# A change to a kernel

A Trainium2 kernel in raw Bass. Each change is traced through the code before it is run; then its result is given, and at the end why.

## The inputs

From the reference program:

~~~python
kernel_name = 'mk_xattn_seq_d1_seqx_r4_a8b0ba'
_drawn_inputs = setup_inputs
def setup_inputs(seed: int=0):
    np.random.seed(seed)
    _w = jnp.asarray
    def _rec_inputs():
        import jax
        import jax.numpy as jnp
        _rk = jax.random.key(seed)
        x = -0.0003929 + 0.9999 * jax.random.normal(jax.random.fold_in(_rk, 1), (1, 2048, 256), jnp.float32)
        _lenS = 2048 - jax.random.randint(jax.random.fold_in(_rk, 7), (1,), 0, max(1, 2048 // 4) + 1, jnp.int32)
        _lenS2 = 1601 - jax.random.randint(jax.random.fold_in(_rk, 8), (1,), 0, max(1, 1601 // 4) + 1, jnp.int32)
        _ctx_1024P = jax.random.normal(jax.random.fold_in(_rk, 11), (1, 16, 256), jnp.float32)
        _ctx_1024c = jax.random.dirichlet(jax.random.fold_in(_rk, 511), 0.3 * jnp.ones((16,), jnp.float32), (1, 1601))
        _ctx_1024t = jnp.einsum('bsk,bkd->bsd', _ctx_1024c, _ctx_1024P)
        _ctx_1024t = _ctx_1024t * jax.lax.rsqrt(jnp.mean(jnp.square(_ctx_1024t)) + 1e-12) * 0.953939
        ctx_1024 = 0.000227908 + 0.99994 * (_ctx_1024t + 0.3 * jax.random.normal(jax.random.fold_in(_rk, 611), (1, 1601, 256), jnp.float32))
        itok_BxS_0_255 = jax.random.randint(jax.random.fold_in(_rk, 12), (1, 2048), 0, 64, jnp.int32)
        return (x, ctx_1024, itok_BxS_0_255)
    x, ctx_1024, itok_BxS_0_255 = _rec_inputs()
    def _L0_xattn_setup():
        import jax, jax.numpy as jnp
        import numpy as np
        import math
        EPS_RMS = 1.1920929e-07
        EPS_DEN = 1e-06
        def rmsnorm(x, gamma):
            ms = jnp.mean(x * x, axis=-1, keepdims=True)
            return x * jax.lax.rsqrt(ms + EPS_RMS) * gamma
        key = jax.random.key(seed)
        ks = jax.random.split(key, 8)
        B, T, K, D = (4, 1024, 64, 256)
        x_tokens = jax.random.normal(ks[0], (B, T, D), dtype=jnp.float32)
        ctx = jax.random.normal(ks[1], (B, K, D), dtype=jnp.float32)
        idx = jnp.sort(jax.random.randint(ks[2], (B, T), 0, K), axis=-1)
        s = 1.0 / math.sqrt(D)
        Wq = jax.random.normal(ks[3], (D, D), dtype=jnp.float32) * s
        Wk = jax.random.normal(ks[4], (D, D), dtype=jnp.float32) * s
        Wv = jax.random.normal(ks[5], (D, D), dtype=jnp.float32) * s
        Wo = jax.random.normal(ks[6], (D, D), dtype=jnp.float32) * s
        return {'x_tokens': x_tokens, 'ctx': ctx, 'ctx_index_per_token': idx, 'gamma_q': jnp.ones((D,), jnp.float32), 'gamma_kv': jnp.ones((D,), jnp.float32), 'Wq': Wq, 'Wk': Wk, 'Wv': Wv, 'Wo': Wo}
    _L0_xattn_all = _L0_xattn_setup()
    _L0_xattn_in = {k: v for k, v in _L0_xattn_all.items() if k in ('gamma_q', 'gamma_kv', 'Wq', 'Wk', 'Wv', 'Wo')}
    del _L0_xattn_all
    return {'x': x, 'ctx_1024': ctx_1024, 'itok_BxS_0_255': itok_BxS_0_255, 'L0_xattn_gamma_q': _L0_xattn_in['gamma_q'], 'L0_xattn_gamma_kv': _L0_xattn_in['gamma_kv'], 'L0_xattn_Wq': _L0_xattn_in['Wq'], 'L0_xattn_Wk': _L0_xattn_in['Wk'], 'L0_xattn_Wv': _L0_xattn_in['Wv'], 'L0_xattn_Wo': _L0_xattn_in['Wo']}
def setup_inputs(seed=0):
    import zlib
    import numpy as np
    out = dict(_drawn_inputs(seed))
    spreads = {'L0_xattn_gamma_q': (1.0, 0.2), 'L0_xattn_gamma_kv': (1.0, 0.2)}
    factors = {}
    for name, (base, spread) in spreads.items():
        noise = np.random.default_rng([zlib.crc32(name.encode()), seed]).standard_normal(out[name].shape)
        drawn = base * np.exp(spread * noise) if base else spread * noise
        out[name] = jnp.asarray(drawn.astype(out[name].dtype))
    for name, factor in factors.items():
        out[name] = (out[name] * factor).astype(out[name].dtype)
    return out
~~~

## The kernel

This version passes the check below. Parts that the changes do not touch are left out, as marked.

~~~python
from contextlib import ExitStack
import numpy as np
import concourse.bass as bass
from concourse import mybir
F32 = mybir.dt.float32
F32R = mybir.dt.float32r
I32 = mybir.dt.int32
ALU = mybir.AluOpType
ACT = mybir.ActivationFunctionType
AX_X = mybir.AxisListType.X
P = 128
EPS_RMS = 1.1920929e-07
EPS_DEN = 1e-06
HEADS = 16
NEIGHBOURS = 3
KEYS = 1601
HALF = P // 2
BLOCKS = -(-(KEYS + 1) // HALF)
ALIAS = BLOCKS * HALF - 1
ROWS = BLOCKS * HALF + 2
def local_attention(nc, x, x_t, ctx, ctx_t, index_row, index_cols, gamma_q, gamma_kv, wq_t, wkv_t, wo_t, y):
    T, D = x.shape
    HD = D // HEADS
    C = D // P
    PAIR = 2 * P
    PAIRS = T // PAIR
    LAST = PAIRS - 1
    ND = NEIGHBOURS * D
    G = 2 * ND
    NH = 2 * NEIGHBOURS * HEADS
    BOUND = EPS_DEN * HD
    SQUARE_SCALE = (BOUND / D) ** 0.5
    with ExitStack() as stack:
        def sb(name, shape, dt=F32):
            return stack.enter_context(nc.sbuf_tensor(name, shape, dt))
        def sem(name):
            return stack.enter_context(nc.semaphore(name))
        wq = sb("wq", [P, C, D])
        wkv = sb("wkv", [P, C, 2 * D])
        wo = sb("wo", [P, C, D])
# ... lines 41 to 46 stand in the diff
        key_half = sb("key_half", [P, 1])
        key = sb("key", [P, 1])
        off_centre = sb("off_centre", [P, T // P])
        reach_part = sb("reach_part", [P, 1])
        reach_max = sb("reach_max", [1, 1])
        beyond = sb("beyond", [1, 1], I32)
        cx = sb("cx", [P, NEIGHBOURS, D])
# ... lines 54 to 68 stand in the diff
        bound = sb("bound", [P, T // P])
        onehot = sb("onehot", [P, T], F32R)
        q = sb("q", [P, 2, 2, D])
        prod = sb("prod", [P, G])
# ... lines 73 to 78 left out
        weight_n = sb("weight_n", [P, 2, NH])
        wv = sb("wv", [P, 2, G])
        part = sb("part", [P, 2, D])
# ... lines 82 to 92 stand in the diff
        ps_v = stack.enter_context(nc.psum_tensor("ps_v", [P, G], F32))
        ps_qy = stack.enter_context(nc.psum_tensor("ps_qy", [P, 2, D], F32))
        ps_t = stack.enter_context(nc.psum_tensor("ps_t", [P, C, PAIR], F32))
        in_index_part = sem("in_index_part")
        in_cx = sem("in_cx")
        in_cx_t = sem("in_cx_t")
        in_index = sem("in_index")
        in_index_rest = sem("in_index_rest")
        in_k = sem("in_k")
        in_v = sem("in_v")
        in_q = sem("in_q")
# ... lines 104 to 109 stand in the diff
        key_half_ready = sem("key_half_ready")
        key_ready = sem("key_ready")
        off_centre_ready = sem("off_centre_ready")
        part_max_ready = sem("part_max_ready")
        part_max_turned = sem("part_max_turned")
        max_ready = sem("max_ready")
        beyond_ready = sem("beyond_ready")
        wq_ready = sem("wq_ready")
# ... lines 118 to 132 stand in the diff
        bound_ready = sem("bound_ready")
        k_picked = sem("k_picked")
        v_picked = sem("v_picked")
# ... lines 136 to 143 left out
        v_weighed = sem("v_weighed")
# ... lines 145 to 147 left out
        turned_copied = sem("turned_copied")
        y_ready = sem("y_ready")
# ... lines 150 to 154 left out
        last_turned_copied = [sem("last_turned_copied_0"), sem("last_turned_copied_1")]
        last_y_ready = sem("last_y_ready")
        last_finished = sem("last_finished")
        far_in = sem("far_in")
# ... lines 159 to 190 stand in the diff
        x_t_tiles = x_t.rearrange("(c p) t -> p c t", p=P)
# ... lines 192 to 210 stand in the diff
            sp.dma_start(wq[:], wq_t.rearrange("(c p) n -> p c n", p=P)).then_inc(in_q, 16)
            def load(p):
                if p >= 2:
                    sp.wait_ge(in_x[p % 2], 32 * (p // 2))
                    sp.wait_ge(q_ready, p - 1)
                sp.dma_start(xt[:, p % 2], x_t_tiles[:, :, p * PAIR:(p + 1) * PAIR]).then_inc(in_x[p % 2], 16)
                sp.dma_start(xs[:, 2 * p:2 * p + 2], x_tiles[:, 2 * p:2 * p + 2]).then_inc(in_x[p % 2], 16)
            def store(p):
                sp.wait_ge(finished, p + 1)
                sp.dma_start(y_tiles[:, 2 * p:2 * p + 2], xs[:, 2 * p:2 * p + 2]).then_inc(stored, 16)
            load(0)
            sp.dma_start(wkv[:, :, D:2 * D], wkv_t_tiles[:, :, D:2 * D]).then_inc(in_v, 16)
            load(1)
            sp.dma_start(index_all[:, PAIR:T], index_row[:, PAIR:T].broadcast_to([P, T - PAIR])).then_inc(in_index_rest, 16)
            sp.dma_start(wo[:], wo_t.rearrange("(c p) n -> p c n", p=P)).then_inc(in_o, 16)
# ... lines 226 to 242 stand in the diff
                store(p)
            for a in range(2):
                sp.wait_ge(last_finished, a + 1)
                n = 2 * LAST + a
                sp.dma_start(y_tiles[:, n], xs[:, n]).then_inc(stored, 16)
            sp.wait_ge(stored, 16 * (PAIRS + 1))
        @block.scalar
# ... lines 250 to 282 stand in the diff
                    reach(act, bound_ready, n)
                    nc.scalar.activation(x_sq[:], xs[:, n], ACT.Square, scale=SQUARE_SCALE,
                                         accum_out=bound[:, n:n + 1]).then_inc(bound_ready, 1)
            def copy_q(p):
                act.wait_ge(q_ready, p + 1)
                reach(act, multiplied, p - 1)
                nc.scalar.activation(q[:, p % 2], ps_qy[:], ACT.Copy).then_inc(q_copied, 1)
            def copy_turned(p):
                act.wait_ge(turned, p + 1)
                reach(act, y_ready, p - 1)
                nc.scalar.activation(o_t[:, p % 2], ps_t[:], ACT.Copy).then_inc(turned_copied, 1)
            def copy_y(p):
                act.wait_ge(y_ready, p + 1)
                reach(act, finished, p - 1)
                nc.scalar.activation(y_sb[:, p % 2], ps_qy[:], ACT.Copy).then_inc(y_copied, 1)
            def weigh(p):
                act.wait_ge(scored, 2 * p + 2)
                reach(act, weighed, p)
                nc.scalar.activation(positive[:], score[:, p % 2], ACT.Relu).then_inc(clipped, 1)
# ... lines 302 to 311 stand in the diff
                if 1 <= p <= PAIRS:
                    weigh(p - 1)
                if p >= 4:
                    copy_y(p - 4)
                if 3 <= p <= LAST + 2:
                    copy_turned(p - 3)
                if p + 2 <= LAST:
# ... lines 319 to 359 stand in the diff
            nc.vector.tensor_reduce(reach_part[:], off_centre[:], AX_X, ALU.max,
                                    apply_absolute_value=True).then_inc(part_max_ready, 1)
            dve.wait_ge(key_int_ready, 1)
            nc.vector.tensor_scalar(key_half[:], key_int[:], float(HALF), -float(HALF), ALU.is_ge,
# ... lines 364 to 377 stand in the diff
                dve.wait_ge(in_index_rest, 16)
                dve.wait_ge(in_index, 16)
                nc.vector.memset(far_k[:], 0.0).then_inc(far_cleared, 1)
                nc.vector.memset(far_v[:], 0.0).then_inc(far_cleared, 1)
# ... lines 382 to 396 stand in the diff
                                                ALU.mult).then_inc(far_alias_ready, 1)
                        dve.wait_ge(far_alias_ready, (b - 1) * PAIRS + p + 1)
                        nc.vector.scalar_tensor_tensor(out=far_index[:], in0=pair_index, scalar=KEYS + 1.0,
                                                       in1=far_alias[:], op0=ALU.min, op1=ALU.add).then_inc(far_index_ready, 1)
                        dve.wait_ge(far_index_ready, (b - 1) * PAIRS + p + 1)
                        nc.vector.tensor_scalar(far_onehot[:], far_index[:], far_key[:, 0:1], None,
                                                ALU.is_equal).then_inc(far_onehot_ready, 1)
                        dve.wait_ge(far_picked, (b - 1) * PAIRS + p + 1)
                        for far, ps in ((far_k, ps_k), (far_v, ps_v)):
# ... lines 406 to 420 stand in the diff
                    if p <= LAST:
                        dve.wait_ge(k_picked, p + 1)
                        nc.vector.tensor_tensor(ps_k[:], ps_k[:], far_k[:, p], ALU.add).then_inc(far_k_joined, 1)
                        dve.wait_ge(far_k_joined, p + 1)
                    if p >= 2:
                        dve.wait_ge(v_picked, p - 1)
                        ps = values_bank(p - 2)
                        nc.vector.tensor_tensor(ps[:], ps[:], far_v[:, p - 2], ALU.add).then_inc(far_v_joined, 1)
                        dve.wait_ge(far_v_joined, p - 1)
            def multiply_keys(p):
                dve.wait_ge(k_picked, p + 1)
                dve.wait_ge(q_copied, p + 1)
                reach(dve, scored, 2 * p)
                nc.vector.tensor_tensor(prod[:].rearrange(by_pair, a=2, j=NEIGHBOURS),
                                        ps_k[:].rearrange(by_pair, a=2, j=NEIGHBOURS),
                                        q[:, p % 2].unsqueeze(2).to_broadcast([P, 2, NEIGHBOURS, D]),
                                        ALU.mult).then_inc(multiplied, 1)
            def sum_heads(p, a):
                dve.wait_ge(multiplied, p + 1)
                reach(dve, clipped, p - 1)
                nc.vector.tensor_reduce(score[:, p % 2, a * NH // 2:(a + 1) * NH // 2],
                                        prod[:, a * ND:(a + 1) * ND].rearrange("p (n d) -> p n d", d=HD), AX_X,
                                        ALU.add).then_inc(scored, 1)
            def sum_weights(p):
                dve.wait_ge(weighed, p + 1)
                nc.vector.tensor_reduce(total[:].rearrange("p (a h) -> p a h", a=2),
                                        weight[:].rearrange("p (a j h) -> p a h j", a=2, j=NEIGHBOURS), AX_X,
                                        ALU.add).then_inc(totalled, 1)
            def bound_total(p):
                dve.wait_ge(totalled, p + 1)
                dve.wait_ge(bound_ready, 2 * p + 2)
                nc.vector.scalar_tensor_tensor(out=total_b[:].rearrange("p (a h) -> p a h", a=2),
                                               in0=bound[:, 2 * p:2 * p + 2].unsqueeze(2).to_broadcast([P, 2, HEADS]),
                                               scalar=BOUND * EPS_RMS,
                                               in1=total[:].rearrange("p (a h) -> p a h", a=2), op0=ALU.add,
                                               op1=ALU.max).then_inc(bounded, 1)
            def invert_total(p):
                dve.wait_ge(bounded, p + 1)
                nc.vector.reciprocal(inverse[:], total_b[:]).then_inc(inverted, 1)
            def normalise(p):
                dve.wait_ge(inverted, p + 1)
                reach(dve, v_weighed, 2 * p - 2)
                nc.vector.tensor_tensor(weight_n[:, p % 2].rearrange("p (a j h) -> p a j h", a=2, j=NEIGHBOURS),
                                        weight[:].rearrange("p (a j h) -> p a j h", a=2, j=NEIGHBOURS),
                                        inverse[:].rearrange("p (a h) -> p a h", a=2).unsqueeze(2).to_broadcast([P, 2, NEIGHBOURS, HEADS]),
                                        ALU.mult).then_inc(normalised, 1)
            def weigh_values(p, a):
                dve.wait_ge(normalised, p + 1)
                dve.wait_ge(v_picked, p + 1)
                reach(dve, summed, p - 1)
                nc.vector.tensor_tensor(wv[:, p % 2, a * ND:(a + 1) * ND].rearrange("p (n d) -> p n d", d=HD),
                                        values_bank(p)[:, a * ND:(a + 1) * ND].rearrange("p (n d) -> p n d", d=HD),
                                        weight_n[:, p % 2, a * NH // 2:(a + 1) * NH // 2].unsqueeze(2).to_broadcast([P, NH // 2, HD]),
                                        ALU.mult).then_inc(v_weighed, 1)
            for p in range(PAIRS):
                join_far(p)
                multiply_keys(p)
                sum_heads(p, 0)
                if p >= 1:
# ... lines 480 to 488 stand in the diff
                    weigh_values(p - 2, 0)
                if p >= 1:
                    invert_total(p - 1)
                if p >= 2:
                    weigh_values(p - 2, 1)
# ... lines 494 to 503 stand in the diff
            weigh_values(LAST, 0)
            weigh_values(LAST, 1)
            w = wv[:, LAST % 2].rearrange(by_pair, a=2, j=NEIGHBOURS)
            dve.wait_ge(summed, LAST)
            dve.wait_ge(turned, LAST - 1)
            for a in range(2):
                dve.wait_ge(v_weighed, 2 * LAST + a + 1)
                nc.vector.tensor_tensor(part[:, a], w[:, a, 0], w[:, a, 1], ALU.add).then_inc(last_half_summed, 1)
# ... lines 512 to 524 stand in the diff
            nc.gpsimd.affine_select(out=ident[:], in_=ident[:], compare_op=ALU.not_equal, fill=1.0, base=0,
                                    pattern=[[-1, P]], channel_multiplier=1).then_inc(ident_ready, 1)
            def sum_neighbours(p):
                pool.wait_ge(v_weighed, 2 * p + 2)
                reach(pool, summed, p)
                w = wv[:, p % 2].rearrange(by_pair_pool, a=2, j=NEIGHBOURS)
                nc.gpsimd.tensor_tensor(part[:], w[:, :, 0], w[:, :, 1], ALU.add).then_inc(half_summed, 1)
                pool.wait_ge(half_summed, p + 1)
                reach(pool, turned, p - 1)
                nc.gpsimd.tensor_tensor(o[:, p % 2], part[:], w[:, :, 2], ALU.add).then_inc(summed, 1)
            def add_x(p):
                pool.wait_ge(y_copied, p + 1)
                nc.gpsimd.tensor_tensor(xs[:, 2 * p:2 * p + 2], xs[:, 2 * p:2 * p + 2], y_sb[:, p % 2],
                                        ALU.add).then_inc(finished, 1)
            by_pair_pool = "p (a j d) -> p a j d"
            for p in range(LAST + 2):
                if p < LAST:
                    sum_neighbours(p)
                if p >= 2:
# ... lines 544 to 566 stand in the diff
                pe.wait_ge(in_x[p % 2], 32 * (p // 2 + 1))
                if p == 0:
                    pe.wait_ge(wq_ready, C)
                reach(pe, q_copied, p)
                reach(pe, y_copied, p - 5)
                for a in range(2):
                    for c in range(C):
                        last = nc.tensor.matmul(ps_qy[:, a], xt[:, p % 2, c, a * P:(a + 1) * P], wq[:, c],
                                                start=c == 0, stop=c == C - 1)
                last.then_inc(q_ready, 1)
# ... lines 577 to 589 stand in the diff
                for a in range(2):
                    for c in range(C):
                        last = nc.tensor.transpose(ps_t[:, c, a * P:(a + 1) * P], o[:, p % 2, a, c * P:(c + 1) * P], ident[:])
                last.then_inc(turned, 1)
            def project_out(p):
                pe.wait_ge(turned_copied, p + 1)
                pe.wait_ge(q_copied, min(p + 6, PAIRS))
                reach(pe, y_copied, p)
                if p == 0:
                    pe.wait_ge(in_o, 16)
                for a in range(2):
                    for c in range(C):
# ... lines 602 to 635 stand in the diff
                if p + 1 <= LAST:
                    pick_keys(p + 1)
                if p >= 3:
# ... lines 639 to 659 stand in the diff
                    last = nc.tensor.matmul(last_y[a], o_t[:, LAST % 2, c, a * P:(a + 1) * P], wo[:, c],
                                            start=c == 0, stop=c == C - 1)
                last.then_inc(last_y_ready, 1)
def kernel(x, ctx_1024, itok_BxS_0_255, L0_xattn_gamma_q, L0_xattn_gamma_kv, L0_xattn_Wq, L0_xattn_Wk, L0_xattn_Wv,
# ... lines 664 to 668 left out
    zeros = np.zeros((ROWS - len(ctx) - 2, ctx.shape[1]), ctx.dtype)
    ctx = np.concatenate([zeros[:1], ctx, zeros, ctx[:1]])
    index = np.asarray(itok_BxS_0_255)
    arrays = {
# ... lines 673 to 677 left out
        "index_cols": index.reshape(P, -1),
# ... lines 679 to 692 left out
~~~

## The check

Each version is built for the chip and then run in the instruction-level simulator with its race detector on. The run must end, and the outputs must be finite and agree with the reference within bounds. A version can fail by a data race, a semaphore race, a deadlock, NaN or inf, wrong values, a read of memory that it has not written, or a refusal by the build. The simulator fills memory that was never written with NaN and refuses most reads of bytes that still belong to an earlier tile.

## Change 1, to the kernel above

~~~diff
--- before.py
+++ after.py
@@ -41,6 +41,8 @@
         gq = sb("gq", [P, C])
         gkv = sb("gkv", [P, C])
         ident = sb("ident", [P, P])
+        zeros = sb("zeros", [P, P])
+        zeros_root = sb("zeros_root", [P, 1])
         index_all = sb("index_all", [P, T], I32)
         index_part = sb("index_part", [P, T // P], I32)
         key_int = sb("key_int", [P, 1], I32)
@@ -54,15 +56,14 @@
         cx_sq = sb("cx_sq", [P, D])
         cx_t = sb("cx_t", [P, C, HALF + 2])
         cx_tg = sb("cx_tg", [P, C, NEIGHBOURS, 2, HALF])
+        table = sb("table", [P, 2, ND], F32R)
         sums = sb("sums", [P, NEIGHBOURS])
-        mean = sb("mean", [P, NEIGHBOURS])
+        mean_4th = sb("mean_4th", [P, NEIGHBOURS])
+        half_root = sb("half_root", [P, NEIGHBOURS])
+        half_root_inv = sb("half_root_inv", [P, NEIGHBOURS])
+        ratio = sb("ratio", [P, NEIGHBOURS])
         root = sb("root", [P, NEIGHBOURS])
-        root_inv = sb("root_inv", [P, NEIGHBOURS])
-        ratio = sb("ratio", [P, NEIGHBOURS])
-        root_2 = sb("root_2", [P, NEIGHBOURS])
         rescale = sb("rescale", [P, NEIGHBOURS])
-        scaled = sb("scaled", [P, 2, ND])
-        table = sb("table", [P, 2, ND], F32R)
         xs = sb("xs", [P, T // P, D])
         xt = sb("xt", [P, 2, C, PAIR])
         x_sq = sb("x_sq", [P, D])
@@ -82,11 +83,16 @@
         o = sb("o", [P, 2, 2, D])
         o_t = sb("o_t", [P, 2, C, PAIR])
         y_sb = sb("y_sb", [P, 2, 2, D])
+        far_cx = sb("far_cx", [P, NEIGHBOURS, D])
+        far_cx_t = sb("far_cx_t", [P, C, HALF + 2])
+        far_cx_tg = prod[:, 0:C * NEIGHBOURS * P].rearrange("p (c j a v) -> p c j a v", c=C, j=NEIGHBOURS, a=2)
+        far_table = sb("far_table", [P, 2, ND], F32R)
+        far_rescale = sb("far_rescale", [P, NEIGHBOURS])
         far_key = sb("far_key", [P, 1])
         far_onehot = sb("far_onehot", [P, PAIR], F32R)
         far_alias = sb("far_alias", [P, PAIR])
         far_index = sb("far_index", [P, PAIR])
-        far_start = sb("far_start", [P, 2])
+        far_start = sb("far_start", [P, 1])
         far_k = sb("far_k", [P, PAIRS, G])
         far_v = sb("far_v", [P, PAIRS, G])
         ps_k = stack.enter_context(nc.psum_tensor("ps_k", [P, G], F32))
@@ -104,6 +110,7 @@
         in_o = sem("in_o")
         in_x = [sem("in_x_even"), sem("in_x_odd")]
         stored = sem("stored")
+        zeros_ready = sem("zeros_ready")
         ident_zero = sem("ident_zero")
         ident_ready = sem("ident_ready")
         key_int_ready = sem("key_int_ready")
@@ -118,15 +125,15 @@
         cx_tg_ready = sem("cx_tg_ready")
         rows_squared = sem("rows_squared")
         mean_ready = sem("mean_ready")
+        half_root_ready = sem("half_root_ready")
+        half_root_inv_ready = sem("half_root_inv_ready")
+        ratio_ready = sem("ratio_ready")
         root_ready = sem("root_ready")
-        root_inv_ready = sem("root_inv_ready")
-        ratio_ready = sem("ratio_ready")
-        root_2_ready = sem("root_2_ready")
         rescale_ready = sem("rescale_ready")
-        projected = sem("projected")
-        scaled_ready = sem("scaled_ready")
-        rounded = sem("rounded")
-        table_ready = sem("table_ready")
+        k_table = dict(projected=sem("k_projected"), rounded=sem("k_rounded"), ready=sem("k_table_ready"))
+        v_table = dict(projected=sem("v_projected"), rounded=sem("v_rounded"), ready=sem("v_table_ready"))
+        far_v_table = dict(projected=sem("far_v_projected"), rounded=sem("far_v_rounded"),
+                           ready=sem("far_v_table_ready"))
         onehot_ready = sem("onehot_ready")
         q_ready = sem("q_ready")
         q_copied = sem("q_copied")
@@ -159,32 +166,12 @@
         far_cleared = sem("far_cleared")
         far_key_ready = sem("far_key_ready")
         far_alias_ready = sem("far_alias_ready")
-        far_clamped = sem("far_clamped")
         far_index_ready = sem("far_index_ready")
-        far_cx_tg_ready = sem("far_cx_tg_ready")
-        far_rows_squared = sem("far_rows_squared")
-        far_mean_ready = sem("far_mean_ready")
-        far_root_ready = sem("far_root_ready")
-        far_root_inv_ready = sem("far_root_inv_ready")
-        far_ratio_ready = sem("far_ratio_ready")
-        far_root_2_ready = sem("far_root_2_ready")
-        far_rescale_ready = sem("far_rescale_ready")
-        far_projected = sem("far_projected")
-        far_scaled = sem("far_scaled")
-        far_rounded = sem("far_rounded")
-        far_table_ready = sem("far_table_ready")
         far_onehot_ready = sem("far_onehot_ready")
         far_picked = sem("far_picked")
         far_added = sem("far_added")
         far_k_joined = sem("far_k_joined")
         far_v_joined = sem("far_v_joined")
-        near_steps = dict(tg=cx_tg_ready, squared=rows_squared, mean=mean_ready, root=root_ready,
-                          root_inv=root_inv_ready, ratio=ratio_ready, root_2=root_2_ready, rescale=rescale_ready,
-                          projected=projected, scaled=scaled_ready, rounded=rounded, table=table_ready)
-        far_steps = dict(tg=far_cx_tg_ready, squared=far_rows_squared, mean=far_mean_ready, root=far_root_ready,
-                         root_inv=far_root_inv_ready, ratio=far_ratio_ready, root_2=far_root_2_ready,
-                         rescale=far_rescale_ready, projected=far_projected, scaled=far_scaled, rounded=far_rounded,
-                         table=far_table_ready)
         block = stack.enter_context(nc.Block())
         x_tiles = x.rearrange("(n p) d -> p n d", p=P)
         y_tiles = y.rearrange("(n p) d -> p n d", p=P)
@@ -192,19 +179,18 @@
         ctx_t_tiles = ctx_t.rearrange("(c p) k -> p c k", p=P)
         wkv_t_tiles = wkv_t.rearrange("(c p) n -> p c n", p=P)
         ctx3 = bass.AP(tensor=ctx.tensor, offset=ctx.offset, ap=[[D, BLOCKS * HALF], [D, NEIGHBOURS], [1, D]])
-        TABLE_STEPS = 2 * NEIGHBOURS
         FAR_LOADS = 3 * 16
+        WARM_UPS = 8
         def reach(eng, semaphore, value):
             if not isinstance(value, int) or value > 0:
                 eng.wait_ge(semaphore, value)
         BANK = 512
-        last_t = ps_v[:, 0:D].rearrange("p (c t) -> p c t", c=C)
-        last_y = [ps_v[:, BANK:BANK + D], ps_v[:, 2 * BANK:2 * BANK + D]]
+        last_t = [ps_v[:, a * BANK:a * BANK + D].rearrange("p (c t) -> p c t", c=C) for a in range(2)]
+        last_y = [ps_v[:, 2 * BANK:2 * BANK + D], ps_k[:, 0:D]]
         def values_bank(p):
             return ps_k if p == LAST else ps_v
         @block.sync
         def _(sp):
-            sp.dma_start(index_part[:], index_cols).then_inc(in_index_part, 16)
             sp.dma_start(cx[0:HALF], ctx3[0:HALF]).then_inc(in_cx, 16)
             sp.dma_start(cx[HALF:P], ctx3[0:HALF]).then_inc(in_cx, 16)
             sp.dma_start(wkv[:, :, 0:D], wkv_t_tiles[:, :, 0:D]).then_inc(in_k, 16)
@@ -226,17 +212,12 @@
             sp.wait_ge(beyond_ready, 1)
             is_beyond = sp.value_load(beyond[0:1, 0:1], min_val=0, max_val=1)
             with sp.If(is_beyond > 0):
-                sp.wait_ge(in_cx, 32)
-                sp.wait_ge(in_cx_t, 32)
                 with sp.Fori(1, BLOCKS) as b:
-                    sp.wait_ge(far_table_ready, (b - 1) * TABLE_STEPS + 1)
-                    sp.dma_start(cx_t[:], ctx_t_tiles[:, :, bass.ds(b * HALF, HALF + 2)]).then_inc(far_in, 16)
-                    sp.dma_start(cx[0:HALF], ctx3[bass.ds(b * HALF, HALF)]).then_inc(far_in, 16)
-                    sp.dma_start(cx[HALF:P], ctx3[bass.ds(b * HALF, HALF)]).then_inc(far_in, 16)
-                sp.wait_ge(far_table_ready, (BLOCKS - 1) * TABLE_STEPS + 1)
-                sp.dma_start(cx_t[:], ctx_t_tiles[:, :, 0:HALF + 2]).then_inc(far_in, 16)
-                sp.dma_start(cx[0:HALF], ctx3[0:HALF]).then_inc(far_in, 16)
-                sp.dma_start(cx[HALF:P], ctx3[0:HALF]).then_inc(far_in, 16)
+                    sp.wait_ge(cx_tg_ready, b * C)
+                    sp.wait_ge(rows_squared, b * NEIGHBOURS)
+                    sp.dma_start(far_cx_t[:], ctx_t_tiles[:, :, bass.ds(b * HALF, HALF + 2)]).then_inc(far_in, 16)
+                    sp.dma_start(far_cx[0:HALF], ctx3[bass.ds(b * HALF, HALF)]).then_inc(far_in, 16)
+                    sp.dma_start(far_cx[HALF:P], ctx3[bass.ds(b * HALF, HALF)]).then_inc(far_in, 16)
             for p in range(2, PAIRS):
                 load(p)
             for p in range(LAST):
@@ -250,33 +231,37 @@
         def _(act):
             act.dma_start(cx_t[:], ctx_t_tiles[:, :, 0:HALF + 2]).then_inc(in_cx_t, 16)
             act.dma_start(gkv[:], gamma_kv).then_inc(in_cx_t, 16)
+            act.dma_start(index_part[:], index_cols).then_inc(in_index_part, 16)
             act.dma_start(gq[:], gamma_q).then_inc(in_q, 16)
             act.dma_start(index_all[:, 0:PAIR], index_row[:, 0:PAIR].broadcast_to([P, PAIR])).then_inc(in_index, 16)
-            def row_roots(arrived, count, steps, n):
-                act.wait_ge(arrived, count)
+            def row_roots(rows, n):
                 for j in range(NEIGHBOURS):
-                    reach(act, steps["squared"], n * NEIGHBOURS + j + (steps is far_steps))
-                    nc.scalar.activation(cx_sq[:], cx[:, j], ACT.Square,
-                                         accum_out=sums[:, j:j + 1]).then_inc(steps["squared"], 1)
-                act.wait_ge(steps["mean"], n + 1)
-                nc.scalar.activation(root[:], mean[:], ACT.Sqrt).then_inc(steps["root"], 1)
-            def round_table(kv, steps, n):
+                    reach(act, rows_squared, n * NEIGHBOURS + j)
+                    nc.scalar.activation(cx_sq[:], rows[:, j], ACT.Square,
+                                         accum_out=sums[:, j:j + 1]).then_inc(rows_squared, 1)
+                act.wait_ge(mean_ready, n + 1)
+                nc.scalar.activation(half_root[:], mean_4th[:], ACT.Sqrt).then_inc(half_root_ready, 1)
+            def round_table(to, kv, scale, steps, n):
+                ps = (ps_k, ps_v)[kv]
                 for j in range(NEIGHBOURS):
-                    act.wait_ge(steps["scaled"], n * TABLE_STEPS + kv * NEIGHBOURS + j + 1)
-                    nc.scalar.activation(table[:, kv, j * D:(j + 1) * D], scaled[:, kv, j * D:(j + 1) * D],
-                                         ACT.Copy).then_inc(steps["rounded"], 1)
+                    act.wait_ge(steps["projected"], n * 2 + j // 2 + 1)
+                    nc.scalar.activation(to[:, kv, j * D:(j + 1) * D], ps[:, j * D:(j + 1) * D], ACT.Copy,
+                                         scale=scale[:, j:j + 1]).then_inc(steps["rounded"], 1)
+            act.wait_ge(zeros_ready, 1)
+            nc.scalar.activation(zeros_root[:], zeros[:, 0:1], ACT.Sqrt)
+            act.wait_ge(in_cx, 32)
+            row_roots(cx, 0)
+            act.wait_ge(rescale_ready, 1)
+            round_table(table, 0, rescale, k_table, 0)
             act.wait_ge(beyond_ready, 1)
             is_beyond = act.value_load(beyond[0:1, 0:1], min_val=0, max_val=1)
             with act.If(is_beyond > 0):
-                act.wait_ge(in_cx_t, 32)
-                nc.scalar.activation(cx_sq[:, 0:1], gkv[:, 0:1], ACT.Square).then_inc(far_rows_squared, 1)
                 with act.Fori(1, BLOCKS) as b:
-                    row_roots(far_in, b * FAR_LOADS, far_steps, b - 1)
-                    round_table(0, far_steps, b - 1)
-                    round_table(1, far_steps, b - 1)
-                act.wait_ge(far_in, BLOCKS * FAR_LOADS)
-                act.wait_ge(far_rows_squared, 1 + (BLOCKS - 1) * NEIGHBOURS)
-            row_roots(in_cx, 32, near_steps, 0)
+                    act.wait_ge(far_in, b * FAR_LOADS)
+                    row_roots(far_cx, b)
+                    act.wait_ge(rescale_ready, b + 1)
+                    round_table(far_table, 0, far_rescale, k_table, b)
+                    round_table(far_table, 1, far_rescale, far_v_table, b - 1)
             def squares(p):
                 act.wait_ge(in_x[p % 2], 32 * (p // 2 + 1))
                 for n in (2 * p, 2 * p + 1):
@@ -302,10 +287,9 @@
                 act.wait_ge(clipped, p + 1)
                 reach(act, normalised, p)
                 nc.scalar.activation(weight[:], positive[:], ACT.Square).then_inc(weighed, 1)
-            round_table(0, near_steps, 0)
             copy_q(0)
             squares(0)
-            round_table(1, near_steps, 0)
+            round_table(table, 1, rescale, v_table, 0)
             copy_q(1)
             squares(1)
             for p in range(PAIRS + 3):
@@ -319,41 +303,36 @@
                     copy_q(p + 2)
                     squares(p + 2)
             act.wait_ge(last_turned, 1)
-            nc.scalar.activation(o_t[:, LAST % 2, :, 0:P], ps_t[:, :, 0:P], ACT.Copy).then_inc(last_turned_copied[0], 1)
+            nc.scalar.activation(o_t[:, LAST % 2, :, 0:P], last_t[0], ACT.Copy).then_inc(last_turned_copied[0], 1)
         @block.vector
         def _(dve):
-            def scale_context(arrived, count, steps):
-                dve.wait_ge(arrived, count)
+            def scale_context(to, columns):
                 for c in range(C):
-                    first = cx_t[:, c, 0:HALF]
+                    first = columns[:, c, 0:HALF]
                     around = bass.AP(tensor=first.tensor, offset=first.offset,
                                      ap=[first.ap[0], [1, NEIGHBOURS], [0, 2], [1, HALF]])
-                    nc.vector.tensor_scalar(cx_tg[:, c], around, gkv[:, c:c + 1], None,
-                                            ALU.mult).then_inc(steps["tg"], 1)
-            def invert_norm(steps, n):
-                dve.wait_ge(steps["squared"], (n + 1) * NEIGHBOURS + (steps is far_steps))
-                nc.vector.tensor_scalar(mean[:], sums[:], 1.0 / D, EPS_RMS, ALU.mult, ALU.add).then_inc(steps["mean"], 1)
-                dve.wait_ge(steps["root"], n + 1)
-                nc.vector.reciprocal(root_inv[:], root[:]).then_inc(steps["root_inv"], 1)
-                dve.wait_ge(steps["root_inv"], n + 1)
-                nc.vector.tensor_tensor(ratio[:], mean[:], root_inv[:], ALU.mult).then_inc(steps["ratio"], 1)
-                dve.wait_ge(steps["ratio"], n + 1)
-                nc.vector.tensor_tensor(root_2[:], root[:], ratio[:], ALU.add).then_inc(steps["root_2"], 1)
-                dve.wait_ge(steps["root_2"], n + 1)
-                nc.vector.reciprocal(rescale[:], root_2[:]).then_inc(steps["rescale"], 1)
-                dve.wait_ge(steps["rescale"], n + 1)
-            def fill_table(kv, steps, n):
+                    nc.vector.tensor_scalar(to[:, c], around, gkv[:, c:c + 1], None,
+                                            ALU.mult).then_inc(cx_tg_ready, 1)
+            def take_mean(n):
+                dve.wait_ge(rows_squared, (n + 1) * NEIGHBOURS)
+                nc.vector.tensor_scalar(mean_4th[:], sums[:], 0.25 / D, 0.25 * EPS_RMS, ALU.mult, ALU.add).then_inc(mean_ready, 1)
+            def invert_norm(to, n):
+                dve.wait_ge(half_root_ready, n + 1)
+                nc.vector.reciprocal(half_root_inv[:], half_root[:]).then_inc(half_root_inv_ready, 1)
+                dve.wait_ge(half_root_inv_ready, n + 1)
+                nc.vector.tensor_tensor(ratio[:], mean_4th[:], half_root_inv[:], ALU.mult).then_inc(ratio_ready, 1)
+                dve.wait_ge(ratio_ready, n + 1)
+                nc.vector.tensor_tensor(root[:], half_root[:], ratio[:], ALU.add).then_inc(root_ready, 1)
+                dve.wait_ge(root_ready, n + 1)
+                nc.vector.reciprocal(to[:], root[:]).then_inc(rescale_ready, 1)
+            def fill_table(to, kv, scale, steps, n):
                 ps = (ps_k, ps_v)[kv]
-                first = n * TABLE_STEPS + kv * NEIGHBOURS
-                for j in range(NEIGHBOURS):
-                    dve.wait_ge(steps["projected"], n * 4 + kv * 2 + j // 2 + 1)
-                    nc.vector.tensor_scalar(scaled[:, kv, j * D:(j + 1) * D], ps[:, j * D:(j + 1) * D],
-                                            rescale[:, j:j + 1], 2.0, ALU.mult, ALU.mult).then_inc(steps["scaled"], 1)
                 for j in range(NEIGHBOURS):
                     at = slice(j * D, (j + 1) * D)
-                    dve.wait_ge(steps["rounded"], first + j + 1)
-                    nc.vector.tensor_tensor(table[HALF:P, kv, at], scaled[HALF:P, kv, at],
-                                            table[HALF:P, kv, at].bitcast(F32), ALU.subtract).then_inc(steps["table"], 1)
+                    dve.wait_ge(steps["rounded"], n * NEIGHBOURS + j + 1)
+                    nc.vector.scalar_tensor_tensor(out=to[HALF:P, kv, at], in0=ps[HALF:P, at],
+                                                   scalar=scale[HALF:P, j:j + 1], in1=to[HALF:P, kv, at].bitcast(F32),
+                                                   op0=ALU.mult, op1=ALU.subtract).then_inc(steps["ready"], 1)
             dve.wait_ge(in_index_part, 16)
             nc.vector.tensor_scalar(off_centre[:], index_part[:], -(HALF - 1) / 2, None, ALU.add).then_inc(off_centre_ready, 1)
             dve.wait_ge(off_centre_ready, 1)
@@ -364,14 +343,25 @@
                                     ALU.mult).then_inc(key_half_ready, 1)
             dve.wait_ge(key_half_ready, 1)
             nc.vector.tensor_tensor(key[:], key_int[:], key_half[:], ALU.add).then_inc(key_ready, 1)
-            dve.wait_ge(part_max_turned, 1)
-            nc.vector.tensor_reduce(reach_max[:], ps_t[0:1, 0, 0:P], AX_X, ALU.max).then_inc(max_ready, 1)
-            dve.wait_ge(max_ready, 1)
-            nc.vector.tensor_scalar(beyond[:], reach_max[:], float(HALF // 2), None, ALU.is_gt).then_inc(beyond_ready, 1)
-            dve.wait_ge(key_ready, 1)
             def find(first, end):
                 nc.vector.tensor_scalar(onehot[:, first:end], index_all[:, first:end], key[:, 0:1], None,
                                         ALU.is_equal).then_inc(onehot_ready, 1)
+            dve.wait_ge(in_cx_t, 32)
+            scale_context(cx_tg, cx_t)
+            dve.wait_ge(part_max_turned, 1)
+            nc.vector.tensor_reduce(reach_max[:], ps_t[0:1, 0, 0:P], AX_X, ALU.max).then_inc(max_ready, 1)
+            take_mean(0)
+            dve.wait_ge(max_ready, 1)
+            nc.vector.tensor_scalar(beyond[:], reach_max[:], float(HALF // 2), None, ALU.is_gt).then_inc(beyond_ready, 1)
+            invert_norm(rescale, 0)
+            dve.wait_ge(key_ready, 1)
+            dve.wait_ge(in_index, 16)
+            find(0, PAIR)
+            dve.wait_ge(in_q, 32)
+            for c in range(C):
+                nc.vector.tensor_scalar(wq[:, c], wq[:, c], gq[:, c:c + 1], None, ALU.mult).then_inc(wq_ready, 1)
+            dve.wait_ge(rescale_ready, 1)
+            fill_table(table, 0, rescale, k_table, 0)
             dve.wait_ge(beyond_ready, 1)
             is_beyond = dve.value_load(beyond[0:1, 0:1], min_val=0, max_val=1)
             with dve.If(is_beyond > 0):
@@ -382,15 +372,18 @@
                 nc.vector.tensor_copy(far_key[:], key[:]).then_inc(far_key_ready, 1)
                 dve.wait_ge(far_cleared, 2)
                 dve.wait_ge(far_key_ready, 1)
-                nc.vector.memset(far_start[:, 0:1], 0.0).then_inc(far_added, 1)
-                nc.vector.memset(far_start[:, 1:2], 0.0).then_inc(far_table_ready, 1)
+                dve.wait_ge(k_table["ready"], NEIGHBOURS)
+                nc.vector.memset(far_start[:], 0.0).then_inc(far_added, 1)
                 with dve.Fori(1, BLOCKS) as b:
-                    scale_context(far_in, b * FAR_LOADS, far_steps)
+                    dve.wait_ge(far_in, b * FAR_LOADS)
+                    scale_context(far_cx_tg, far_cx_t)
                     nc.vector.tensor_scalar(far_key[:], far_key[:], float(HALF), None, ALU.add).then_inc(far_key_ready, 1)
                     dve.wait_ge(far_key_ready, b + 1)
-                    invert_norm(far_steps, b - 1)
-                    fill_table(0, far_steps, b - 1)
-                    fill_table(1, far_steps, b - 1)
+                    take_mean(b)
+                    invert_norm(far_rescale, b)
+                    dve.wait_ge(rescale_ready, b + 1)
+                    fill_table(far_table, 0, far_rescale, k_table, b)
+                    fill_table(far_table, 1, far_rescale, far_v_table, b - 1)
                     with dve.Fori(0, PAIRS) as p:
                         pair_index = index_all[:, bass.ds(p * PAIR, PAIR)]
                         nc.vector.tensor_scalar(far_alias[:], pair_index, -1.0, ALIAS + 1.0, ALU.is_equal,
@@ -406,15 +399,6 @@
                             at = far[:, bass.ds(p, 1)].rearrange("p a g -> p (a g)")
                             nc.vector.tensor_tensor(at, at, ps[:], ALU.add).then_inc(far_added, 1)
                 dve.wait_ge(far_added, 1 + 2 * PAIRS * (BLOCKS - 1))
-                dve.wait_ge(far_in, BLOCKS * FAR_LOADS)
-            scale_context(in_cx_t, 32, near_steps)
-            dve.wait_ge(in_q, 32)
-            for c in range(C):
-                nc.vector.tensor_scalar(wq[:, c], wq[:, c], gq[:, c:c + 1], None, ALU.mult).then_inc(wq_ready, 1)
-            dve.wait_ge(in_index, 16)
-            find(0, PAIR)
-            invert_norm(near_steps, 0)
-            fill_table(0, near_steps, 0)
             by_pair = "p (a j d) -> p a j d"
             def join_far(p):
                 with dve.If(is_beyond > 0):
@@ -480,9 +464,9 @@
                     sum_weights(p - 1)
                 sum_heads(p, 1)
                 if p == 0:
-                    fill_table(1, near_steps, 0)
                     dve.wait_ge(in_index_rest, 16)
                     find(PAIR, T)
+                    fill_table(table, 1, rescale, v_table, 0)
                 if p >= 1:
                     bound_total(p - 1)
                 if p >= 2:
@@ -494,10 +478,10 @@
                 if p >= 1:
                     normalise(p - 1)
             join_far(LAST + 1)
+            sum_weights(LAST)
             weigh_values(LAST - 1, 0)
-            sum_weights(LAST)
+            bound_total(LAST)
             weigh_values(LAST - 1, 1)
-            bound_total(LAST)
             invert_total(LAST)
             normalise(LAST)
             join_far(LAST + 2)
@@ -512,13 +496,15 @@
                 dve.wait_ge(last_half_summed, a + 1)
                 nc.vector.tensor_tensor(o[:, LAST % 2, a], part[:, a], w[:, a, 2], ALU.add).then_inc(last_summed, 1)
             dve.wait_ge(last_turned, 2)
-            nc.vector.tensor_copy(o_t[:, LAST % 2, :, P:PAIR], last_t[:]).then_inc(last_turned_copied[1], 1)
+            dve.wait_ge(y_ready, LAST - 1)
+            nc.vector.tensor_copy(o_t[:, LAST % 2, :, P:PAIR], last_t[1]).then_inc(last_turned_copied[1], 1)
             for a in range(2):
                 dve.wait_ge(last_y_ready, a + 1)
                 n = 2 * LAST + a
                 nc.vector.tensor_tensor(xs[:, n], xs[:, n], last_y[a], ALU.add).then_inc(last_finished, 1)
         @block.gpsimd
         def _(pool):
+            nc.gpsimd.memset(zeros[:], 0.0).then_inc(zeros_ready, 1)
             nc.gpsimd.memset(ident[:], 0.0).then_inc(ident_zero, 1)
             nc.gpsimd.iota(key_int[:], [[0, 1]], base=0, channel_multiplier=1).then_inc(key_int_ready, 1)
             pool.wait_ge(ident_zero, 1)
@@ -544,23 +530,22 @@
                     add_x(p - 2)
         @block.tensor
         def _(pe):
-            def project_context(kv, steps, n):
+            def project_context(columns, kv, steps):
                 ps = (ps_k, ps_v)[kv]
-                pe.wait_ge(steps["tg"], (n + 1) * C)
                 for j in range(NEIGHBOURS):
                     for c in range(C):
-                        rows = cx_tg[:, c, j].rearrange("p a v -> p (a v)")
+                        rows = columns[:, c, j].rearrange("p a v -> p (a v)")
                         last = nc.tensor.matmul(ps[:, j * D:(j + 1) * D], rows, wkv[:, c, kv * D:(kv + 1) * D],
                                                 start=c == 0, stop=c == C - 1)
                     if j > 0:
                         last.then_inc(steps["projected"], 1)
-            def pick(ps, onehots, kv):
+            def pick(ps, onehots, rows, kv):
                 for a in range(2):
                     at = a * ND
                     while at < (a + 1) * ND:
                         end = min((a + 1) * ND, (at // BANK + 1) * BANK)
                         last = nc.tensor.matmul(ps[:, at:end], onehots[:, a * P:(a + 1) * P],
-                                                table[:, kv, at - a * ND:end - a * ND], start=True, stop=True)
+                                                rows[:, kv, at - a * ND:end - a * ND], start=True, stop=True)
                         at = end
                 return last
             def project_q(p):
@@ -577,13 +562,13 @@
             def pick_keys(p):
                 pe.wait_ge(onehot_ready, 1 if p == 0 else 2)
                 reach(pe, multiplied, p)
-                pick(ps_k, onehot[:, p * PAIR:(p + 1) * PAIR], 0).then_inc(k_picked, 1)
+                pick(ps_k, onehot[:, p * PAIR:(p + 1) * PAIR], table, 0).then_inc(k_picked, 1)
             def pick_values(p):
                 if p == LAST:
                     pe.wait_ge(multiplied, PAIRS)
                 else:
                     reach(pe, v_weighed, 2 * p)
-                pick(values_bank(p), onehot[:, p * PAIR:(p + 1) * PAIR], 1).then_inc(v_picked, 1)
+                pick(values_bank(p), onehot[:, p * PAIR:(p + 1) * PAIR], table, 1).then_inc(v_picked, 1)
             def turn(p):
                 pe.wait_ge(summed, p + 1)
                 reach(pe, turned_copied, p)
@@ -602,34 +587,37 @@
                         last = nc.tensor.matmul(ps_qy[:, a], o_t[:, p % 2, c, a * P:(a + 1) * P], wo[:, c],
                                                 start=c == 0, stop=c == C - 1)
                 last.then_inc(y_ready, 1)
+            pe.wait_ge(zeros_ready, 1)
+            for _ in range(WARM_UPS):
+                nc.tensor.matmul(ps_v[:, 0:P], zeros[:], zeros[:], start=True, stop=True)
             pe.wait_ge(part_max_ready, 1)
             pe.wait_ge(ident_ready, 1)
             nc.tensor.transpose(ps_t[0:1, 0, 0:P], reach_part[:], ident[:]).then_inc(part_max_turned, 1)
+            pe.wait_ge(in_k, 16)
+            pe.wait_ge(cx_tg_ready, C)
+            project_context(cx_tg, 0, k_table)
+            project_q(0)
             pe.wait_ge(beyond_ready, 1)
             is_beyond = pe.value_load(beyond[0:1, 0:1], min_val=0, max_val=1)
-            pe.wait_ge(in_k, 16)
             with pe.If(is_beyond > 0):
                 pe.wait_ge(in_v, 16)
                 with pe.Fori(1, BLOCKS) as b:
                     pe.wait_ge(far_added, (b - 1) * (2 * PAIRS) + 1)
-                    project_context(0, far_steps, b - 1)
-                    project_context(1, far_steps, b - 1)
+                    pe.wait_ge(cx_tg_ready, (b + 1) * C)
+                    project_context(far_cx_tg, 0, k_table)
+                    project_context(far_cx_tg, 1, far_v_table)
                     with pe.Fori(0, PAIRS) as p:
-                        pe.wait_ge(far_table_ready, b * TABLE_STEPS + 1)
+                        pe.wait_ge(far_v_table["ready"], b * NEIGHBOURS)
                         pe.wait_ge(far_onehot_ready, (b - 1) * PAIRS + p + 1)
                         pe.wait_ge(far_added, ((b - 1) * PAIRS + p) * 2 + 1)
-                        pick(ps_k, far_onehot, 0)
-                        pick(ps_v, far_onehot, 1).then_inc(far_picked, 1)
+                        pick(ps_k, far_onehot, far_table, 0)
+                        pick(ps_v, far_onehot, far_table, 1).then_inc(far_picked, 1)
                 pe.wait_ge(far_added, 1 + 2 * PAIRS * (BLOCKS - 1))
-            project_context(0, near_steps, 0)
-            project_q(0)
-            pe.wait_ge(table_ready, NEIGHBOURS)
+            pe.wait_ge(k_table["ready"], NEIGHBOURS)
             pick_keys(0)
             pe.wait_ge(in_v, 16)
-            project_context(1, near_steps, 0)
+            project_context(cx_tg, 1, v_table)
             project_q(1)
-            pe.wait_ge(table_ready, TABLE_STEPS)
-            pick_values(0)
             for p in range(PAIRS):
                 if p >= 4:
                     project_out(p - 4)
@@ -639,21 +627,22 @@
                     turn(p - 3)
                 if p + 2 <= LAST:
                     project_q(p + 2)
-                if p >= 2:
+                if p == 1:
+                    pe.wait_ge(v_table["ready"], NEIGHBOURS)
+                if p >= 1:
                     pick_values(p - 1)
             pick_values(LAST)
             for p in (LAST - 3, LAST - 2):
                 project_out(p)
                 turn(p + 1)
-            project_out(LAST - 1)
-            pe.wait_ge(turned_copied, LAST)
             pe.wait_ge(v_weighed, 2 * LAST)
             for a in range(2):
                 pe.wait_ge(last_summed, a + 1)
                 for c in range(C):
-                    to = ps_t[:, c, 0:P] if a == 0 else last_t[:, c]
-                    last = nc.tensor.transpose(to, o[:, LAST % 2, a, c * P:(c + 1) * P], ident[:])
+                    last = nc.tensor.transpose(last_t[a][:, c], o[:, LAST % 2, a, c * P:(c + 1) * P], ident[:])
                 last.then_inc(last_turned, 1)
+            project_out(LAST - 1)
+            pe.wait_ge(v_weighed, 2 * PAIRS)
             for a in range(2):
                 pe.wait_ge(last_turned_copied[a], 1)
                 for c in range(C):
~~~

### Trace

1. Hunks in order. T=2048, D=256, C=2, PAIRS=8, LAST=7, ND=768, G=1536, BANK=512.
- SBUF: adds `zeros`, `zeros_root`, `mean_4th`, `half_root`, `half_root_inv`, `far_cx`, `far_cx_t`, `far_table`, `far_rescale`; drops `mean`, `root_inv`, `root_2`, `scaled`; `far_cx_tg` aliases `prod`.
- Semaphores: `zeros_ready`, `k_table`, `v_table`, `far_v_table`; far loop shares `cx_tg_ready`, `rows_squared`.
- `last_t[a]` = `ps_v` banks 0, 1; `last_y` = `ps_v` bank 2, `ps_k` bank 0.
- SP: `index_part` load moves to ACT; far loads go to `far_cx`.
- ACT: `round_table` reads PSUM with `scale`; warm-up Sqrt; near steps move before the `If`.
- DVE: `fill_table` reads `ps[HALF:P]`; prologue reordered; tail reordered; wait on `y_ready`.
- Pool: memset of `zeros`.
- PE: warm-up matmuls; `project_context(cx_tg, 0)` and `project_q(0)` before the `If`; `pick_values(0)` moves to p=1; `project_out(LAST - 1)` moves behind the last transposes.

2. The far path. Indices are drawn in 0..63, so `off_centre` lies within ±31.5, and `is_gt` 32 gives `beyond` = 0. All `If` bodies are skipped; `far_*` buffers are never run.

3. Space. Added per partition: `far_table` 6144, `far_cx` 3072, `far_cx_t` 528, `zeros` 512, about 30 in small tiles; removed `scaled` 6144. Growth is about 4.1 KiB. Lines 73 to 78 are left out, so the total cannot be formed. PSUM is unchanged: 3+3+1+1 banks.

4. Arithmetic. `mean_4th` = m/4, `half_root` = √m/2, `ratio` = (m/4)/(√m/2) = √m/2, `root` = √m, `rescale` = 1/√m. The old value was 1/(2√m) times 2.0. They agree. The chain waits `rows_squared`≥3, `mean_ready`, `half_root_ready`, and so on, each incremented once.

5. Warm-ups. `zeros` is written by Pool and read behind `zeros_ready` by ACT and PE. The matmuls write `ps_v[:, 0:P]` with `start=True`; the next writer of that bank is a later matmul, and the Trainium skill, "PSUM — Partial Sum Buffer", states that matmuls start and complete in program order.

6. K projection against ACT's reads. `project_context` writes j=0 to columns 0:256, j=1 to 256:512 (both bank 0), j=2 to 512:768 (bank 1). `projected` reaches 1 after j=1 and 2 after j=2. `round_table` waits 1, 1, 2 for j=0, 1, 2. ACT reads bank 0 only after PE has left it, bank 1 after j=2. PE's next write to `ps_k` is `pick_keys(0)`, behind `k_table["ready"]`≥3, which follows all three DVE reads and, through `rounded`, all ACT reads. PE against ACT and DVE is ordered.

7. ACT against DVE in the same bank. Before the change ACT read `scaled` in SBUF and only DVE read `ps`. Now both read PSUM.
- ACT j=0 reads `ps_k[:, 0:256]`, bank 0, all 128 partitions, and increments `rounded` to 1.
- ACT j=1 waits only `projected`≥1, already met, and reads `ps_k[:, 256:512]`, bank 0, all quadrants.
- DVE j=0 waits `dve.wait_ge(steps["rounded"], n * NEIGHBOURS + j + 1)` = 1 and reads `ps[HALF:P, 0:256]`, bank 0, quadrants 2 and 3.

Does any line keep DVE j=0 from ACT j=1? ACT does not wait on `ready` within `round_table`, and DVE j=0 does not wait for `rounded`≥2. Both are released by the same event, the end of ACT j=0: DVE has only `find(0, PAIR)` and the `wq` scaling after `invert_norm`, and may already be waiting. The Trainium skill, "PSUM — Partial Sum Buffer", states that any two engines on one bank × quadrant collide, a ScalarE read with a VectorE read included, even at disjoint columns. This is an unordered pair on bank 0, quadrants 2 and 3. DVE j=1 (bank 0) against ACT j=2 (bank 1) is clean. The same pair recurs on `ps_v` bank 0 with `v_table`. Both accesses are reads of different bytes; whether the simulator's detector counts read against read on a bank, the Trainium skill does not say.

8. `table` writes. ACT writes columns j, DVE rewrites `[HALF:P]` of the same columns after `rounded`≥j+1. All DVE SBUF operands start at partition 64, with one PSUM input. PE reads K behind `ready`≥3 and V behind `v_table["ready"]`≥3 at p=1, before `pick_values(0)`. DVE's `fill_table(table, 1…)` sits at p=0 after `sum_heads(0, 1)`, needs ACT's `round_table` after `squares(0)`, which needs `project_context(cx_tg, 1)` after `pick_keys(0)`: no cycle. `pick_values(0)` overwrites `ps_v` after those reads.

9. `ps_t` prologue. DVE reads `ps_t[0:1, 0, 0:P]` behind `part_max_turned`; the next write is `turn(0)`, behind `summed`≥1, far downstream of `max_ready`. `project_q(0)` waits `wq_ready`≥2; DVE reaches it after `invert_norm`, which needs nothing from PE beyond the transpose. ACT's wait on `beyond_ready` is met after `take_mean(0)`.

10. Tail on `ps_v`. Pair 6 values are read by `weigh_values(6, ·)`; `v_weighed`≥14 precedes the transposes. a=0 writes bank 0, ACT copies it after `last_turned`≥1 while PE writes bank 1. DVE copies bank 1 after `last_turned`≥2. `last_y[0]` is bank 2, apart from both.

11. Tail on `ps_k`. `pick_values(7)` fills it; `pe.wait_ge(v_weighed, 2 * PAIRS)` = 16 covers both reads before `last_y[1]` writes bank 0. DVE reads it after `last_y_ready`≥2.

12. Tail on `o_t[:, 1]`. The earlier reader is `project_out(5)`, which takes `y_ready` to 6. DVE waits `y_ready`≥6. ACT has no such wait, but it waits `last_turned`≥1, incremented by a transpose issued after `project_out(5)`; transposes are matmuls, which complete in order. ACT's earlier write `copy_turned(5)` is ordered through `turned_copied`≥6 in `project_out(5)`. The dropped `turned_copied`≥7 guarded `ps_t`, which the last transposes no longer write.

13. Tail cycles. `project_out(6)` waits `turned_copied`≥7 (`copy_turned(6)` at p=9) and `y_copied`≥6 (`copy_y(5)` at p=9, needing `y_ready`≥6). `copy_y(6)` at p=10 needs `y_ready`≥7, so ACT's `last_t[0]` copy comes after `project_out(6)`, which needs nothing from that copy. `last_summed` needs `summed`≥7 and `turned`≥6, both reached without `project_out(6)`. `part` rewrite by DVE is behind `summed`≥7.

14. DVE reorder. `sum_weights(7)` rewrites `total` after `normalise(6)`, whose wait `inverted`≥7 follows `bound_total(6)`. `bound_total(7)` rewrites `total_b` after the same wait. Each keeps its own wait on `weighed` or `totalled`.

15. Weighing. Arithmetic, prologue order and tail close on printed lines. One pair stays open: ACT's `round_table` j=1 and DVE's `fill_table` j=0 on `ps_k` bank 0, quadrants 2 and 3, unordered on every schedule and met in the prologue, then again on `ps_v`. The check counts a PSUM bank conflict as a data race. The forecast is a data race there; should the detector ignore read against read, the version is expected to pass.

Verdict before the run: it fails with a data race (chance of passing: 40 in 100).

### Result

The version failed with a data race.

~~~text
PsumBankConflict: PSUM bank conflict (core 0): DVE READ(ps_k) and the earlier Activation READ(ps_k) both use PSUM bank 0, partitions 64-95, and nothing orders them: the earlier instruction is Activation instruction #12 and engine DVE is only synchronized with Activation instructions through #11.
Prior Instruction I-165 : ACT Activation wait:S[k_projected]>=1 out=[dt.float32r@table_set+256:[[1536, 128], [1, 256]]] in=[dt.float32@ps_k_set+256:[[1536, 128], [1, 256]], 0, dt.float32@rescale_set+1:[[3, 128], [1, 1]], 0] func=ActivationFunctionType.Copy  update:S[k_rounded]++1
Current Instruction I-423 : DVE TensorScalarPtr wait:S[k_rounded]>=1 out=[dt.float32r@table_set+98304:[[1536, 64], [1, 256]]] in=[dt.float32@ps_k_set+98304:[[1536, 64], [1, 256]], dt.float32@rescale_set+192:[[3, 64], [1, 1]], dt.float32@table_set+98304:[[1536, 64], [1, 256]]] op0=AluOpType.mult reverse0=False op1=AluOpType.subtract reverse1=False apply_transpose=False is_tensor_scalar_addr=False is_scalar_tensor_tensor=True is_tensor_tensor_scan=False negate_second_output=False  update:S[k_table_ready]++1
~~~

## Trying a fix

Step 7 found this pair: I-165 is ACT's `round_table` j=1, I-423 DVE's `fill_table` j=0, admitted by `k_rounded` at 1 while I-165 still reads `ps_k` bank 0. DVE must wait for both bank 0 reads; the shared helper also mends `ps_v` and the far tables.

~~~diff
--- before.py
+++ after.py
@@ -330,5 +330,5 @@
                 for j in range(NEIGHBOURS):
                     at = slice(j * D, (j + 1) * D)
-                    dve.wait_ge(steps["rounded"], n * NEIGHBOURS + j + 1)
+                    dve.wait_ge(steps["rounded"], n * NEIGHBOURS + max(j + 1, 2))
                     nc.vector.scalar_tensor_tensor(out=to[HALF:P, kv, at], in0=ps[HALF:P, at],
                                                    scalar=scale[HALF:P, j:j + 1], in1=to[HALF:P, kv, at].bitcast(F32),
~~~

The waits become 2, 2, 3 for j=0, 1, 2. ACT has left bank 0 before DVE enters it, and only ACT's j=2 read of bank 1 may overlap. ACT never waits for `ready` inside `round_table`, so no cycle arises, and no increment or tile changes. The remaining risk is a second fault in the reordered tail or in the left-out lines, though the printed waits there close. Chance of passing: 88 in 100.

The patched version passed the check.

The pass bears out the new wait and shows no second fault on the path taken; the patched version was not run on a chip. The patch cures the fault: the DVE read that it holds back is the colliding one, while ACT's j=2 read of bank 1 may still overlap DVE's bank 0 reads. The change stays whole. The far tables take the same wait through `fill_table`, but `beyond` = 0 skips them, so that part is not proven.

## Why change 1 failed

The rule that decides the case is in the Trainium skill, "PSUM — Partial Sum Buffer": two engines may not access one bank × quadrant at once, read against read and disjoint columns included. Before the change, ACT's copies read `scaled` in SBUF, which kept ACT out of the bank. A chip would be harmed where the two reads overlap in time: that page reports a collision error and wrong data for colliding readers.

The trace in hindsight. The forecast was right, and step 7 decided it. Four details of other steps are false, and none touches the verdict. Step 4 has each semaphore of its chain incremented once, but `rows_squared` is incremented three times, once for each j, as its wait for 3 needs. Step 3 miscounts the small tiles: by tile sizes alone their net growth is 12 bytes (`zeros_root` 4 and `far_rescale` 12, less 4 from `far_start`), so the tile sizes add up to 4124 bytes more, about 4.0 KiB. Step 10 has ACT copy `last_t[0]` while PE writes bank 1, but `copy_y(6)` first waits `y_ready`≥7 from `project_out(6)`, which PE issues after both sets of last transposes. Step 12 says that ACT has no wait on `y_ready`, but that same wait in `copy_y(6)` stands before its copy into `o_t[:, 1]`. The result settles the doubt of steps 7 and 15: the detector does count read against read on a bank. The second pair, on `ps_v` bank 0, was not reported in the failing run, and the patched version does not have it. Step 3 rested on left-out lines and formed no total; the build accepted the space. The patched version keeps the prologue and tail lines of steps 8 to 14 apart from that wait, so the simulator accepts them. The far path of step 2 is not run.

To carry over. When a change lets a second engine read or write a PSUM tensor, map each column slice to its 512-column fp32 bank and check that every two accesses by different engines to one bank and quadrant are ordered, in either direction, and not only those to the slice that one engine takes over from the other.
